# A change to a kernel

A Trainium2 kernel in raw Bass. Each change is traced through the code before it is run; then its result is given, and at the end why.

## The inputs

From the reference program:

~~~python
kernel_name = 'mk_recurrent_d1_jaxref_r8_f9bd36'
~~~

The reference program's inputs, by name, type and shape:

~~~text
L0_attn_x: float32 [1, 2048, 128]
L0_attn_w_qkv: float32 [3072, 128]
L0_attn_w_fproj: float32 [64, 32]
L0_attn_b_fproj: float32 [64]
L0_attn_w_out: float32 [128, 1024]
L0_attn_b_out: float32 [128]
L0_ffn_router_w: float32 [128, 64]
L0_ffn_router_b: float32 [64]
L0_ffn_w1: float32 [64, 128, 32]
L0_ffn_b1: float32 [64, 32]
L0_ffn_w2: float32 [64, 32, 128]
L0_ffn_b2: float32 [64, 128]
L0_ffn_sw1: float32 [2, 128, 256]
L0_ffn_sb1: float32 [2, 256]
L0_ffn_sw2: float32 [2, 256, 128]
L0_ffn_sb2: float32 [2, 128]
~~~

## The kernel

This version passes the check below. Parts that the changes do not touch are left out, as marked.

~~~python
from contextlib import ExitStack
import numpy as np
import concourse.bass as bass
from concourse import mybir
F32 = mybir.dt.float32
F32R = mybir.dt.float32r
F16 = mybir.dt.float16
U32 = mybir.dt.uint32
ALU = mybir.AluOpType
ACT = mybir.ActivationFunctionType
AX = mybir.AxisListType
RMAX = bass.bass_isa.ReduceOp.absmax
P = 128
N = 2048
D = 128
NT = N // P
H = 16
DH = 64
PAIRS = H // 2
QC = 512
NQ = N // QC
QT = QC // P
STEPS = N // (2 * P)
UNITS = 2 * NQ
PAIR_STEPS = UNITS * STEPS
PF = 4
KC = N // 512
LEAD = 3
WCOLS = 5 * DH
E = 64
TOPK = 8
HID = 2560
NB = HID // P
NBR = 2048 // P
NBS = NB - NBR
SHARED = NQ * NBS
DOWN = 3
# ... lines 38 to 40 left out
OW = 2 * DH + 1
DMA = 16
MOVES = 18
# ... lines 44 to 48 left out
def dve_low(L):
    return 512 if 2 <= L % (NQ * STEPS) < 17 else 384
# ... lines 51 to 67 left out
    return out
def head_items():
    return [(k, c) for c in range(4) for k in ("proj", "rot")] + [("v", 0), ("v", 1)]
# ... lines 71 to 76 stand in the diff
            expand, eye, out):
    ctx = ExitStack()
    with ctx:
        def sb(name, shape, dt, where=ctx):
            return where.enter_context(nc.sbuf_tensor(name, shape, dt))
        def sem(name):
            return ctx.enter_context(nc.semaphore(name))
        gate = sb("gate", [P, NT, D], F32)
# ... lines 85 to 87 left out
        sin_sb = sb("sin_sb", [P, N], F32)
        fenc = sb("fenc", [P, N], F32)
        eye_sb = sb("eye_sb", [P, P], F32)
# ... lines 91 to 96 stand in the diff
        mv = sb("mv", [P, NT, 2], F32, early)
        rs = sb("rs", [P, 4, NT], F32, early)
        wf_sb = sb("wf_sb", [32, P], F32, early)
        bf_sb = sb("bf_sb", [P, 1], F32, early)
        rw_sb = sb("rw_sb", [P, E], F32, early)
# ... lines 102 to 110 stand in the diff
        ex = sb("ex", [P, NBR, P], F32R, early)
        w1_hi = sb("w1_hi", [P, HID], F32R, early)
        w1_lo = sb("w1_lo", [P, HID], F32R, early)
        b1_sb = sb("b1_sb", [P, NB], F32, early)
        w2_hi = sb("w2_hi", [P, HID], F32R, early)
        w2_lo = sb("w2_lo", [P, HID], F32R, early)
        b2_sb = sb("b2_sb", [P, D], F32, early)
        b2_hi = sb("b2_hi", [P, D], F32R, early)
        b2_lo = sb("b2_lo", [P, D], F32R, early)
        sb2_sb = sb("sb2_sb", [P, 2], F32, early)
        sb2_sum = sb("sb2_sum", [P, 1], F32, early)
        with ExitStack() as over:
# ... lines 123 to 151 stand in the diff
        pl = sb("pl", [P, 4, 2 * QC], F16)
        max_p = sb("max_p", [P, 2, QT, KC], F32)
        max_n = sb("max_n", [P, 2, QT], F32)
# ... lines 155 to 160 left out
        s_acc = sb("s_acc", [P, NT, D], F32)
        ps_s = ctx.enter_context(nc.psum_tensor("ps_s", [P, 2, 2, 512], F32))
        with ExitStack() as over:
            ps_y = over.enter_context(nc.psum_tensor("ps_y", [P, N], F32))
        ps_a = ctx.enter_context(nc.psum_tensor("ps_a", [P, 2, 512], F32))
# ... lines 166 to 171 stand in the diff
        var_ready, std_ready = sem("var_ready"), sem("std_ready")
# ... lines 173 to 179 stand in the diff
        logit_ready, shifted, exps = sem("logit_ready"), sem("shifted"), sem("exps")
        cw_tok, cw_turned, cw_high, cw_ready = sem("cw_tok"), sem("cw_turned"), sem("cw_high"), sem("cw_ready")
        h_ready, c_ready, sil_ready = sem("h_ready"), sem("c_ready"), sem("sil_ready")
        hid_ready, y_done = sem("hid_ready"), sem("y_done")
        high_shared, high_routed, low_ready = sem("high_shared"), sem("high_routed"), sem("low_ready")
        gate_sil, gate_turned, gate_done = sem("gate_sil"), sem("gate_turned"), sem("gate_done")
        w_loaded, w_high, w_split = sem("w_loaded"), sem("w_high"), sem("w_split")
        wo_loaded = sem("wo_loaded")
        aux_ready, aux_free = sem("aux_ready"), sem("aux_free")
        v_high = sem("v_high")
        rope_a, rope_sum, hi_done, lo_done = sem("rope_a"), sem("rope_sum"), sem("hi_done"), sem("lo_done")
        moved, max_ready, max_high, max_rows = sem("moved"), sem("max_ready"), sem("max_high"), sem("max_rows")
        s_ready, probs_ready = sem("s_ready"), sem("probs_ready")
        pl_dve, pl_pool = sem("pl_dve"), sem("pl_pool")
# ... lines 194 to 221 stand in the diff
                for dst, src, p0 in ((qm1[a][0:DH, c], qk_hi, 0), (qm1[a][DH:P, c], qk_lo, 0),
                                     (km1[a][0:DH, c], qk_hi, DH), (km1[a][DH:P, c], qk_hi, DH),
                                     (qm2[a][0:DH, c], qk_hi, 0), (km2[a][0:DH, c], qk_lo, DH)):
                    sp.dma_start(dst.bitcast(F32), src[p0:p0 + DH, c].bitcast(F32)).then_inc(moved, DMA)
# ... lines 226 to 273 left out
            sp.wait_ge(stored, NQ * DMA)
        @block.tensor
        def _(pe):
            mm = nc.tensor.matmul
            def mm3(dst, s_hi, s_lo, m_hi, m_lo, start=True, stop=True):
# ... lines 279 to 374 stand in the diff
                if k >= 2:
                    pe.wait_ge(aux_free, k - 1 + AP * g)
                if kind == "max":
                    _, U, qt, kc = it
                    a, qc = (U // NQ) % 2, U % NQ
                    if qc == 0 and qt == 0 and kc == 0:
                        pe.wait_ge(moved, DMA * MOVES * (U // NQ + 1) + 2 * DMA * MOVES * g)
                    q0 = qc * QC + qt * P
                    last = mm(dst, qm1[a][:, q0:q0 + P], km1[a][:, kc * 512:(kc + 1) * 512], start=True, stop=True)
                elif kind == "turn_max":
                    U = it[1]
                    pe.wait_ge(max_ready, U + 1 + UNITS * g)
                    last = mm(ps_a[0:QT, bank, 0:P], max_n[:, U % 2, :], eye_sb[:], start=True, stop=True)
                elif kind in ("proj", "rot"):
                    if it == ("proj", 0):
                        pe.wait_ge(w_split, hn + 1)
                    w = slice(0, P) if kind == "proj" else slice(P, 2 * P)
                    t = slice(it[1] * 512, (it[1] + 1) * 512)
                    last = mm3(dst, w_hi[:, w], w_lo[:, w], xh16[:, t], xl16[:, t])
                elif kind == "v":
                    for i in range(8):
                        t = slice((8 * it[1] + i) * P, (8 * it[1] + i + 1) * P)
                        last = mm3(dst[:, i * DH:(i + 1) * DH], xh16[:, t], xl16[:, t], w_hi[:, 2 * P:], w_lo[:, 2 * P:])
                elif kind == "turn_o":
                    pe.wait_ge(o_ready, NQ + it[1] + 1 + UNITS * g)
                    for i in range(QT):
                        last = nc.tensor.transpose(dst[:, i * P:(i + 1) * P], o_sb[:, QT * it[1] + i, :], eye_sb[:])
                else:
                    pe.wait_ge(aux_free, turned + AP * g)
                    pe.wait_ge(wo_loaded, wo_count)
# ... lines 405 to 410 stand in the diff
                if L % STEPS == 0 and i == 0:
                    if qc == 0:
                        pe.wait_ge(moved, DMA * MOVES * (U // NQ + 1) + 2 * DMA * MOVES * g)
                    pe.wait_ge(max_rows, 2 * DMA * (U + 1) + 2 * DMA * UNITS * g)
                if L >= 2 and i == 0:
                    pe.wait_ge(probs_ready, L - 1 + PAIR_STEPS * g)
                q = slice(qc * QC, (qc + 1) * QC)
                kt = slice((2 * (L % STEPS) + i) * P, (2 * (L % STEPS) + i + 1) * P)
                mm(ps_s[:, L % 2, i, :], km1[a][:, kt], qm1[a][:, q], start=True, stop=False)
                last = mm(ps_s[:, L % 2, i, :], km2[a][0:DH + 2, kt], qm2[a][0:DH + 2, q], start=False, stop=True)
                if i == 1:
                    last.then_inc(s_ready, 1)
# ... lines 423 to 446 left out
            def unit(U, g, k, last):
                turned = 0
                for s in range(STEPS):
                    L = U * STEPS + s
# ... lines 451 to 454 left out
                    for what, step, i in parts:
                        what(step, i, g)
                        if n < len(work) and (what is scores or (what is times_v and i in (2, 5))):
                            aux(work[n], k, g, U // NQ + 1 + 2 * g, DMA * (g + 1), turned)
                            k, n = k + 1, n + 1
                            if work[n - 1][0] == "turn_o":
# ... lines 461 to 474 stand in the diff
                for U in range(1, UNITS + 1):
                    kk = unit(U, g, kk, False)
            for U in range(1, UNITS):
                k = unit(U, PAIRS - 1, k, True)
            for it in (("turn_o", NQ - 1), ("out_proj", NQ - 1)):
                aux(it, k, PAIRS - 1, 0, DMA * PAIRS, k)
                k += 1
        @block.scalar
# ... lines 483 to 504 stand in the diff
                    act.wait_ge(low_ready, n - 3)
                nc.scalar.activation(hid[:, j % 4, :], ps_s[:, j % 2, 0, :], ACT.Silu, bias=b1_sb[:, j:j + 1])\
                    .then_inc(sil_ready, 1)
            def high_hidden(j, n):
                act.wait_ge(sil_ready, n + 1)
                if not (isinstance(n, int) and n < 4):
                    act.wait_ge(y_done, n - 3)
                nc.scalar.activation(hid_hi[:, j % 4, :], hid[:, j % 4, :], ACT.Copy).then_inc(high_shared, 1)
            def silu_gate(tc):
                act.wait_ge(y_done, tc * NBR + (SHARED + NBR))
                if not (isinstance(tc, int) and tc == 0):
# ... lines 516 to 521 stand in the diff
            with act.Fori(0, NQ - 1) as t:
                for i in range(NBS):
                    silu(NBR + i, t * NBS + (NBS + i))
                    high_hidden(NBR + i, t * NBS + (NBS + i))
# ... lines 526 to 536 stand in the diff
                act.wait_ge(s_ready, L + 1 + PAIR_STEPS * g)
                if L >= PF:
                    act.wait_ge(pl_dve, L - PF + 1 + PAIR_STEPS * g)
                    act.wait_ge(pl_pool, L - PF + 1 + PAIR_STEPS * g)
                if L >= 4:
                    act.wait_ge(pv_done, L - 3 + PAIR_STEPS * g)
                nc.scalar.activation(pf[:, L % PF, :].rearrange("p (i q) -> p i q", i=2), ps_s[:, L % 2, :, :],
# ... lines 544 to 554 stand in the diff
                                     ps_o[:].rearrange("p b (i c) -> p b i c", i=2)[:, :, :, 0:OW],
                                     ACT.Copy).then_inc(acc_copied, 1)
            def unit(U, g, last):
                for s in range(STEPS):
                    L = U * STEPS + s
                    if s == 0 and not (isinstance(g, int) and U + UNITS * g == 0):
                        take_sums(U, g)
                    if not (last and L + LEAD >= PAIR_STEPS):
                        exp_step(L + LEAD, g)
# ... lines 564 to 571 stand in the diff
            with act.Fori(0, PAIRS - 1) as g:
                for U in range(1, UNITS + 1):
                    unit(U, g, False)
# ... lines 575 to 578 left out
        def _(dve):
            V = nc.vector
            seq = [0]
            def link(ins):
                seq[0] += 1
                ins.then_inc(dve_seq, 1)
                dve.wait_ge(dve_seq, seq[0])
# ... lines 586 to 609 left out
            V.tensor_tensor(rw_lo[:], rw_sb[:], rw_hi[:].bitcast(F32), ALU.subtract).then_inc(rw_split, 1)
            dve.wait_ge(b2_high, 1)
            V.tensor_tensor(b2_lo[:], b2_sb[:], b2_hi[:].bitcast(F32), ALU.subtract).then_inc(b2_split, 1)
            for c in range(4):
                t = slice(c * 512, (c + 1) * 512)
# ... lines 615 to 620 stand in the diff
            for b in range(2):
                ins = V.tensor_tensor(logit[:, 8 * b:8 * b + 8, :], ps_s[:, b, 1, :].rearrange("p (t e) -> p t e", t=8),
                                      rb_sb[:].unsqueeze(1).to_broadcast([P, 8, E]), ALU.add)
            link(ins)
# ... lines 625 to 630 stand in the diff
            link(V.tensor_tensor(prob[:], prob[:], rstat[:, 2, :].unsqueeze(2).to_broadcast([P, NT, E]), ALU.mult))
            for i in range(NT):
                ins = V.max(top[:, i, :], prob[:, i, :])
# ... lines 634 to 641 left out
            for i in range(2):
                ins = V.tensor_tensor(cwt[:, :, i, :], logit[:], rstat[:, 4, :].unsqueeze(2).to_broadcast([P, NT, E]), ALU.mult)
            ins.then_inc(cw_tok, 1)
            for c in range(4):
                dve.wait_ge(cw_turned, c + 1)
                t = slice(c * 512, (c + 1) * 512)
# ... lines 648 to 695 stand in the diff
                dve.wait_ge(aux_ready, k + 1 + AP * g)
                if kind == "max":
                    _, U, qt, kc = it
                    V.tensor_reduce(max_p[:, U % 2, qt, kc:kc + 1], src, AX.X, ALU.max).then_inc(aux_free, 1)
                elif kind == "turn_max":
# ... lines 701 to 703 left out
                    src = ps_a[0:QT, k % 2, 0:P]
# ... lines 705 to 718 left out
                elif kind == "v":
                    src = src.rearrange("p (t d) -> p t d", t=8)
# ... lines 721 to 723 left out
                    V.tensor_tensor(v_sb[vpar][:, t, DH + 1:OW], src, v_sb[vpar][:, t, 0:DH], ALU.subtract).then_inc(aux_free, 1)
                elif kind == "turn_o":
                    V.tensor_copy(ot_sb[:], src).then_inc(aux_free, 1)
                else:
# ... lines 728 to 733 stand in the diff
            def unit(U, g, k, last):
                hd = U // NQ
                hn = hd + 1 + 2 * g
                for s in range(STEPS):
                    L = U * STEPS + s
# ... lines 739 to 748 left out
                    if not work and not (last and Ln >= PAIR_STEPS):
                        low_probs(Ln, g)
                    if s == 1 and not (isinstance(g, int) and U + UNITS * g == 0):
                        take_rec(U, g)
# ... lines 753 to 768 stand in the diff
                for U in range(1, UNITS + 1):
                    kk = unit(U, g, kk, False)
            for U in range(1, UNITS):
# ... lines 772 to 778 left out
            for c in range(NQ):
# ... lines 780 to 782 left out
                                            op0=ALU.mult, op1=ALU.add))
                link(V.tensor_tensor(s_acc[:, t, :], s_acc[:, t, :], gate[:, t, :], ALU.mult))
                V.tensor_tensor(o_sb[:, t, :], s_acc[:, t, :], x_again[:, t, :], ALU.add).then_inc(fin, 1)
# ... lines 786 to 798 stand in the diff
                    low_hidden(i)
# ... lines 800 to 809 stand in the diff
                pool.wait_ge(const_ready, 2 * a + 1)
                G.memset(v_sb[a][:, :, DH:DH + 1], 1.0).then_inc(const_ready, 1)
                pool.wait_ge(const_ready, 2 * a + 2)
            def rope_add(c, hn, k):
                pool.wait_ge(aux_free, k)
# ... lines 815 to 824 stand in the diff
                G.tensor_tensor(pl[:, L % 4, c], pf[:, L % PF, c], ph[:, L % 4, c], ALU.subtract).then_inc(pl_pool, 1)
            def add_parts(U, g):
                pool.wait_ge(acc_copied, U + UNITS * g)
# ... lines 828 to 835 left out
            def unit(U, g, k, last):
                hd = U // NQ
                hn = hd + 1 + 2 * g
                prep = not (last and hd % 2 == 1)
                rot_k = 0
                for s in range(STEPS):
                    L = U * STEPS + s
# ... lines 843 to 853 left out
                        low_part(ROT_AT.index(sl - 3), hn)
                    if s == 1 and post:
                        add_parts(U, g)
# ... lines 857 to 868 stand in the diff
            with pool.Fori(0, PAIRS - 1) as g:
                kk = k
                for U in range(1, UNITS + 1):
# ... lines 872 to 876 left out
def constants():
# ... lines 878 to 884 left out
    four = np.concatenate([np.sin(ff), np.cos(ff)], axis=1).T.astype(np.float32)
# ... lines 886 to 899 left out
    w_head = _np.concatenate([w[0], w[1], w[0][:, swap], w[1][:, swap], w[2]], axis=1).transpose(0, 2, 1)
    w1 = _np.concatenate([i["ffn_w1"].transpose(1, 0, 2).reshape(D, -1), i["ffn_sw1"].transpose(1, 0, 2).reshape(D, -1)], axis=1)
    b1 = _np.concatenate([i["ffn_b1"].reshape(-1), i["ffn_sb1"].reshape(-1)]).reshape(NB, P).T
    w2 = _np.concatenate([i["ffn_w2"].reshape(-1, D), i["ffn_sw2"].reshape(-1, D)]).reshape(NB, P, D).transpose(1, 0, 2).reshape(P, HID)
    wf = i["attn_w_fproj"].T
    bf = i["attn_b_fproj"][:, None]
# ... lines 906 to 911 left out
        "rb": _np.tile(i["ffn_router_b"], (P, 1)), "w1": w1, "b1": b1, "w2": w2,
# ... lines 913 to 921 left out
~~~

## The check

Each version is built for the chip and then run in the instruction-level simulator with its race detector on. The run must end, and the outputs must be finite and agree with the reference within bounds. A version can fail by a data race, a semaphore race, a deadlock, NaN or inf, wrong values, a read of memory that it has not written, or a refusal by the build. The simulator fills memory that was never written with NaN and refuses most reads of bytes that still belong to an earlier tile. The race detector takes semaphore waits and drains, with what follows from them, as order. Queue order serves between TensorE's matmuls and transposes, except in the row-tile case below; on another engine it does not order a compute instruction's write after an earlier compute instruction's read, whatever the distance. It also counts as data races, when nothing orders them, two engines on one PSUM bank and 32-partition quadrant, reads included; two matmuls from different row tiles of one tiling mode into one bank and quadrant; and two Pool instructions in which different Q7 cores both read or both write the same 16 partitions, the cores being counted from each operand's start partition. A wait on an engine's compute instruction covers its earlier compute instructions. Most reads of SBUF or PSUM bytes last written under another tensor's name are refused, padding included.

## Change 1, to the kernel above

~~~diff
--- before.py
+++ after.py
@@ -71,6 +71,7 @@
 def max_items(U):
     return [("max", U, i // KC, i % KC) for i in range(QT * KC)]
 PRE = head_items() + max_items(0) + [("turn_max", 0)] + max_items(1)[:2 * (STEPS - MAX_AT)]
+FIRST = PRE.index(("turn_max", 0)) + 4
 A1 = len(PRE) + sum(len(items(0, s, False)) for s in range(STEPS))
 AP = sum(len(items(U, s, False)) for U in range(1, UNITS + 1) for s in range(STEPS))
 def program(nc, x, w_head, wqkv_all, wf, bf, four, cos, sin, w_out, b_out, rw, rb, w1, b1, w2, b2, sb2,
@@ -91,6 +92,19 @@
         bout_sb = sb("bout_sb", [P, D], F32)
         wmax = sb("wmax", [P, 4], F32)
         early = ExitStack()
+        with ExitStack() as over:
+            four_sb = sb("four_sb", [32, N], F32, over)
+        cwt = sb("cwt", [P, NT, 2, E], F32, early)
+        logit = sb("logit", [P, NT, E], F32, early)
+        prob = sb("prob", [P, NT, E], F32, early)
+        rest = sb("rest", [P, NT, E], F32, early)
+        with ExitStack() as over:
+            xn = sb("xn", [P, NT, D], F32, over)
+            w1_sb = sb("w1_sb", [P, HID], F32, over)
+            w2_sb = sb("w2_sb", [P, HID], F32, over)
+        wqkv_sb = sb("wqkv_sb", [P, 3 * H * DH], F32, early)
+        hid_hi = sb("hid_hi", [P, 4, 512], F32R, early)
+        hid_lo = sb("hid_lo", [P, 4, 512], F32R, early)
         x_hi = sb("x_hi", [P, N], F32R, early)
         x_lo = sb("x_lo", [P, N], F32R, early)
         stats = sb("stats", [P, NT, 6], F32, early)
@@ -102,9 +116,6 @@
         rw_hi = sb("rw_hi", [P, E], F32R, early)
         rw_lo = sb("rw_lo", [P, E], F32R, early)
         rb_sb = sb("rb_sb", [P, E], F32, early)
-        logit = sb("logit", [P, NT, E], F32, early)
-        prob = sb("prob", [P, NT, E], F32, early)
-        rest = sb("rest", [P, NT, E], F32, early)
         top = sb("top", [P, NT, TOPK], F32, early)
         rstat = sb("rstat", [P, 5, NT], F32, early)
         cw = sb("cw", [P, N], F32R, early)
@@ -123,29 +134,19 @@
             ex_in = sb("ex_in", [P, NBR, P], F32, over)
         hid = sb("hid", [P, 4, 512], F32, early)
         gate_t = sb("gate_t", [P, 512], F32, early)
-        with ExitStack() as over:
-            four_sb = sb("four_sb", [32, N], F32, over)
-        cwt = sb("cwt", [P, NT, 2, E], F32, early)
-        with ExitStack() as over:
-            xn = sb("xn", [P, NT, D], F32, over)
-            w1_sb = sb("w1_sb", [P, HID], F32, over)
-            w2_sb = sb("w2_sb", [P, HID], F32, over)
-        hid_hi = sb("hid_hi", [P, 4, 512], F32R, early)
-        hid_lo = sb("hid_lo", [P, 4, 512], F32R, early)
-        wqkv_sb = sb("wqkv_sb", [P, 3 * H * DH], F32, early)
         early.close()
+        turn1 = sb("turn1", [P, 2, 512], F32)
+        turn2 = sb("turn2", [P, 2, 512], F32)
+        qk_hi = sb("qk_hi", [P, N], F32R)
+        qk_lo = sb("qk_lo", [P, N], F32R)
+        w_in = sb("w_in", [P, WCOLS], F32)
+        w_hi = sb("w_hi", [P, WCOLS], F16)
+        w_lo = sb("w_lo", [P, WCOLS], F16)
         qm1 = [sb(f"qm1_{a}", [P, N], F32R) for a in range(2)]
         km1 = [sb(f"km1_{a}", [P, N], F32R) for a in range(2)]
         qm2 = [sb(f"qm2_{a}", [P, N], F32R) for a in range(2)]
         km2 = [sb(f"km2_{a}", [P, N], F32R) for a in range(2)]
-        turn1 = sb("turn1", [P, 2, 512], F32)
-        turn2 = sb("turn2", [P, 2, 512], F32)
-        qk_hi = sb("qk_hi", [P, N], F32R)
-        qk_lo = sb("qk_lo", [P, N], F32R)
         v_sb = [sb(f"v_{a}", [P, NT, VW], F16) for a in range(2)]
-        w_in = sb("w_in", [P, WCOLS], F32)
-        w_hi = sb("w_hi", [P, WCOLS], F16)
-        w_lo = sb("w_lo", [P, WCOLS], F16)
         wo_sb = sb("wo_sb", [P, D], F32)
         pf = sb("pf", [P, PF, 2 * QC], F32)
         ph = sb("ph", [P, 4, 2 * QC], F16)
@@ -166,6 +167,7 @@
         ps_o = ctx.enter_context(nc.psum_tensor("ps_o", [P, 2, 512], F32))
         ld_again = sem("ld_again")
         ld_x = [sem(f"ld_x{c}") for c in range(4)]
+        ld_four = sem("ld_four")
         ld_eye, ld_small, ld_w1, ld_w2, ld_ex = sem("ld_eye"), sem("ld_small"), sem("ld_w1"), sem("ld_w2"), sem("ld_ex")
         ld_pos, ld_wqkv = sem("ld_pos"), sem("ld_wqkv")
         dve_seq = sem("dve_seq")
@@ -173,7 +175,7 @@
         xn_ready, xt_ready = sem("xn_ready"), sem("xt_ready")
         x_high, x_split = sem("x_high"), sem("x_split")
         rw_high, rw_split, b2_high, b2_split = sem("rw_high"), sem("rw_split"), sem("b2_high"), sem("b2_split")
-        mlp_high, mlp_split = sem("mlp_high"), sem("mlp_split")
+        mlp_high, w1_split, w2_split = sem("mlp_high"), sem("w1_split"), sem("w2_split")
         ex_ready = sem("ex_ready")
         fenc_ready, fenc_done = sem("fenc_ready"), sem("fenc_done")
         wmax_ready, wvall_ready = sem("wmax_ready"), sem("wvall_ready")
@@ -194,28 +196,31 @@
         pv_done, acc_copied = sem("pv_done"), sem("acc_copied")
         rec_ready, osum_ready, o_ready = sem("rec_ready"), sem("osum_ready"), sem("o_ready")
         const_ready, fin, stored = sem("const_ready"), sem("fin"), sem("stored")
-        SMALL = 8
+        SMALL = 5
         x_again = pf[:, 0:2, :].rearrange("p a (t d) -> p (a t) d", d=D)
         out_v = out[0].rearrange("(t p) d -> p t d", p=P)
         block = ctx.enter_context(nc.Block())
         @block.sync
         def _(sp):
+            for dst, src in ((wf_sb, wf), (bf_sb, bf), (four_sb, four)):
+                sp.dma_start(dst[:], src).then_inc(ld_four, DMA)
             x_v = x[0].rearrange("(t p) d -> p t d", p=P)
             for c in range(4):
                 sp.dma_start(gate[:, 4 * c:4 * c + 4, :], x_v[:, 4 * c:4 * c + 4, :]).then_inc(ld_x[c], DMA)
             sp.dma_start(eye_sb[:], eye).then_inc(ld_eye, DMA)
-            for dst, src in ((rw_sb, rw), (rb_sb, rb), (wf_sb, wf), (bf_sb, bf), (four_sb, four), (b1_sb, b1),
-                             (b2_sb, b2), (sb2_sb, sb2)):
+            for dst, src in ((rw_sb, rw), (rb_sb, rb), (b1_sb, b1), (b2_sb, b2), (sb2_sb, sb2)):
                 sp.dma_start(dst[:], src).then_inc(ld_small, DMA)
             sp.dma_start(w1_sb[:], w1).then_inc(ld_w1, DMA)
             sp.dma_start(w2_sb[:], w2).then_inc(ld_w2, DMA)
             sp.dma_start(ex_in[:], expand).then_inc(ld_ex, DMA)
             for dst, src in ((cos_sb, cos), (sin_sb, sin), (bout_sb, b_out)):
                 sp.dma_start(dst[:], src).then_inc(ld_pos, DMA)
-            sp.wait_ge(mlp_split, 2)
+            sp.wait_ge(w1_split, 1)
             sp.dma_start(wqkv_sb[:], wqkv_all).then_inc(ld_wqkv, DMA)
+            sp.wait_ge(wmax_ready, 1)
+            sp.wait_ge(cw_turned, 4)
+            sp.dma_start(w_in[:], w_head[0]).then_inc(w_loaded, DMA)
             sp.wait_ge(gate_done, 4)
-            sp.dma_start(w_in[:], w_head[0]).then_inc(w_loaded, DMA)
             def move(first, end, a, chunks):
                 sp.wait_ge(lo_done, chunks + end)
                 c = slice(first * 512, end * 512)
@@ -279,96 +284,6 @@
                 mm(dst, s_hi, m_hi, start=start, stop=False)
                 mm(dst, s_lo, m_hi, start=False, stop=False)
                 return mm(dst, s_hi, m_lo, start=False, stop=stop)
-            pe.wait_ge(ld_eye, DMA)
-            for c in range(4):
-                pe.wait_ge(xn_ready, c + 1)
-                for i in range(4):
-                    last = nc.tensor.transpose(ps_y[:, c * 512 + i * P:c * 512 + (i + 1) * P], xn[:, 4 * c + i, :], eye_sb[:])
-                last.then_inc(xt_ready, 1)
-            pe.wait_ge(rw_split, 1)
-            for i in range(NT):
-                if i % 4 == 0:
-                    pe.wait_ge(x_split, i // 4 + 1)
-                dst = ps_s[:, i // 8, 1, (i % 8) * E:(i % 8 + 1) * E]
-                t = slice(i * P, (i + 1) * P)
-                mm3(dst, x_hi[:, t], x_lo[:, t], rw_hi[:], rw_lo[:], stop=False)
-                last = mm(dst, x_lo[:, t], rw_lo[:], start=False, stop=True)
-            last.then_inc(logit_ready, 1)
-            pe.wait_ge(ld_small, SMALL * DMA)
-            for c in range(4):
-                mm(ps_y[:, c * 512:(c + 1) * 512], wf_sb[:], four_sb[:, c * 512:(c + 1) * 512], start=True, stop=True)\
-                    .then_inc(fenc_ready, 1)
-            def up(tc, j, n):
-                if not (isinstance(n, int) and n < 2):
-                    pe.wait_ge(sil_ready, n - 1)
-                c = slice(j * P, (j + 1) * P)
-                tok = bass.ts(tc, 512)
-                mm3(ps_s[:, j % 2, 0, :], w1_hi[:, c], w1_lo[:, c], x_hi[:, tok], x_lo[:, tok]).then_inc(h_ready, 1)
-                if j < NBR:
-                    if not (isinstance(n, int) and n < SHARED + 2):
-                        pe.wait_ge(hid_ready, n - (SHARED + 1))
-                    mm(ps_s[:, j % 2, 1, :], ex[:, j, :], cw[:, tok], start=True, stop=True).then_inc(c_ready, 1)
-            def down(tc, j, n):
-                if isinstance(n, int) and n < SHARED and n % NBS == 0:
-                    pe.wait_ge(fenc_done, n // NBS + 1)
-                pe.wait_ge(low_ready, n + 1)
-                c = slice(j * P, (j + 1) * P)
-                mm3(ps_y[:, bass.ts(tc, 512)], w2_hi[:, c], w2_lo[:, c], hid_hi[:, j % 4, :], hid_lo[:, j % 4, :],
-                    start=(j == NBR), stop=(j == NBR - 1)).then_inc(y_done, 1)
-            def down_b2(tc):
-                mm(ps_y[:, bass.ts(tc, 512)], b2_hi[:], cw[:, bass.ts(tc, 512)], start=False, stop=False)
-                mm(ps_y[:, bass.ts(tc, 512)], b2_lo[:], cw[:, bass.ts(tc, 512)], start=False, stop=False)
-            def turn_gate(tc):
-                pe.wait_ge(gate_sil, tc + 1)
-                for i in range(4):
-                    last = mm(ps_y[:, bass.ds(tc * 512 + i * P, P)], gate_t[:, i * P:(i + 1) * P], eye_sb[:], start=True, stop=True)
-                last.then_inc(gate_turned, 1)
-            pe.wait_ge(mlp_split, 2)
-            pe.wait_ge(fenc_done, 4)
-            for i in range(NBS):
-                up(0, NBR + i, i)
-                if i >= DOWN:
-                    down(0, NBR + i - DOWN, i - DOWN)
-            with pe.Fori(0, NQ - 1) as t:
-                for i in range(NBS):
-                    up(t + 1, NBR + i, t * NBS + (NBS + i))
-                    if i < DOWN:
-                        down(t, NB - DOWN + i, t * NBS + (NBS + i - DOWN))
-                    else:
-                        down(t + 1, NBR + i - DOWN, t * NBS + (NBS + i - DOWN))
-            pe.wait_ge(cw_tok, 1)
-            for c in range(4):
-                if c >= 2:
-                    pe.wait_ge(cw_ready, c - 1)
-                for i in range(4):
-                    last = nc.tensor.transpose(ps_s[:, c % 2, 1, i * P:(i + 1) * P], cwt[:, 4 * c + i, :, :], eye_sb[:])
-                last.then_inc(cw_turned, 1)
-            pe.wait_ge(cw_ready, 4)
-            pe.wait_ge(ex_ready, 1)
-            pe.wait_ge(b2_split, 1)
-            for j in range(NBR):
-                up(0, j, SHARED + j)
-                if j < DOWN:
-                    down(NQ - 1, NB - DOWN + j, SHARED - DOWN + j)
-                else:
-                    if j == DOWN:
-                        down_b2(0)
-                    down(0, j - DOWN, SHARED + j - DOWN)
-            with pe.Fori(0, NQ - 1) as t:
-                for j in range(NBR):
-                    up(t + 1, j, t * NBR + (SHARED + NBR + j))
-                    if j < DOWN:
-                        down(t, NBR - DOWN + j, t * NBR + (SHARED + NBR + j - DOWN))
-                    else:
-                        if j == DOWN:
-                            down_b2(t + 1)
-                        down(t + 1, j - DOWN, t * NBR + (SHARED + NBR + j - DOWN))
-                    if j == 6:
-                        turn_gate(t)
-            for j in range(NBR - DOWN, NBR):
-                down(NQ - 1, j, SHARED + (NQ - 1) * NBR + j)
-            turn_gate(NQ - 1)
-            pe.wait_ge(gate_done, 4)
             def aux(it, k, g, hn, wo_count, turned):
                 kind, bank = it[0], k % 2
                 dst = ps_a[:, bank, :]
@@ -405,6 +320,106 @@
                     for i in range(QT):
                         last = mm(dst[:, i * P:(i + 1) * P], ot_sb[:, i * P:(i + 1) * P], wo_sb[:], start=True, stop=True)
                 last.then_inc(aux_ready, 1)
+            pe.wait_ge(ld_four, 3 * DMA)
+            for c in range(4):
+                mm(ps_s[:, c // 2, c % 2, :], wf_sb[:], four_sb[:, c * 512:(c + 1) * 512], start=True, stop=True)\
+                    .then_inc(fenc_ready, 1)
+            pe.wait_ge(ld_eye, DMA)
+            for c in range(4):
+                pe.wait_ge(xn_ready, c + 1)
+                for i in range(4):
+                    last = nc.tensor.transpose(ps_y[:, c * 512 + i * P:c * 512 + (i + 1) * P], xn[:, 4 * c + i, :], eye_sb[:])
+                last.then_inc(xt_ready, 1)
+            pe.wait_ge(rw_split, 1)
+            pe.wait_ge(fenc_done, 4)
+            for i in range(NT):
+                if i % 4 == 0:
+                    pe.wait_ge(x_split, i // 4 + 1)
+                dst = ps_s[:, i // 8, 1, (i % 8) * E:(i % 8 + 1) * E]
+                t = slice(i * P, (i + 1) * P)
+                mm3(dst, x_hi[:, t], x_lo[:, t], rw_hi[:], rw_lo[:], stop=False)
+                last = mm(dst, x_lo[:, t], rw_lo[:], start=False, stop=True)
+            last.then_inc(logit_ready, 1)
+            def up(tc, j, n):
+                if not (isinstance(n, int) and n < 2):
+                    pe.wait_ge(sil_ready, n - 1)
+                c = slice(j * P, (j + 1) * P)
+                tok = bass.ts(tc, 512)
+                mm3(ps_s[:, j % 2, 0, :], w1_hi[:, c], w1_lo[:, c], x_hi[:, tok], x_lo[:, tok]).then_inc(h_ready, 1)
+                if j < NBR:
+                    if not (isinstance(n, int) and n < SHARED + 2):
+                        pe.wait_ge(hid_ready, n - (SHARED + 1))
+                    mm(ps_s[:, j % 2, 1, :], ex[:, j, :], cw[:, tok], start=True, stop=True).then_inc(c_ready, 1)
+            def down(tc, j, n):
+                pe.wait_ge(low_ready, n + 1)
+                c = slice(j * P, (j + 1) * P)
+                mm3(ps_y[:, bass.ts(tc, 512)], w2_hi[:, c], w2_lo[:, c], hid_hi[:, j % 4, :], hid_lo[:, j % 4, :],
+                    start=(j == NBR), stop=(j == NBR - 1)).then_inc(y_done, 1)
+            def down_b2(tc):
+                mm(ps_y[:, bass.ts(tc, 512)], b2_hi[:], cw[:, bass.ts(tc, 512)], start=False, stop=False)
+                mm(ps_y[:, bass.ts(tc, 512)], b2_lo[:], cw[:, bass.ts(tc, 512)], start=False, stop=False)
+            def turn_gate(tc):
+                pe.wait_ge(gate_sil, tc + 1)
+                for i in range(4):
+                    last = mm(ps_y[:, bass.ds(tc * 512 + i * P, P)], gate_t[:, i * P:(i + 1) * P], eye_sb[:], start=True, stop=True)
+                last.then_inc(gate_turned, 1)
+            pe.wait_ge(w1_split, 1)
+            for i in range(NBS):
+                up(0, NBR + i, i)
+                if i >= DOWN:
+                    down(0, NBR + i - DOWN, i - DOWN)
+            def shared_chunk(t):
+                for i in range(NBS):
+                    up(t + 1, NBR + i, t * NBS + (NBS + i))
+                    if i < DOWN:
+                        down(t, NB - DOWN + i, t * NBS + (NBS + i - DOWN))
+                    else:
+                        down(t + 1, NBR + i - DOWN, t * NBS + (NBS + i - DOWN))
+                    if isinstance(t, int):
+                        turn_weights(i)
+            def turn_weights(c):
+                pe.wait_ge(cw_tok, 1)
+                if c >= 2:
+                    pe.wait_ge(cw_ready, c - 1)
+                for i in range(4):
+                    last = nc.tensor.transpose(ps_s[:, c % 2, 1, i * P:(i + 1) * P], cwt[:, 4 * c + i, :, :], eye_sb[:])
+                last.then_inc(cw_turned, 1)
+            with pe.Fori(0, NQ - 2) as t:
+                shared_chunk(t)
+            shared_chunk(NQ - 2)
+            pe.wait_ge(cw_ready, 4)
+            pe.wait_ge(ex_ready, 1)
+            pe.wait_ge(b2_split, 1)
+            for j in range(NBR):
+                up(0, j, SHARED + j)
+                if j < DOWN:
+                    down(NQ - 1, NB - DOWN + j, SHARED - DOWN + j)
+                else:
+                    if j == DOWN:
+                        down_b2(0)
+                    down(0, j - DOWN, SHARED + j - DOWN)
+            def routed_chunk(t):
+                for j in range(NBR):
+                    up(t + 1, j, t * NBR + (SHARED + NBR + j))
+                    if j < DOWN:
+                        down(t, NBR - DOWN + j, t * NBR + (SHARED + NBR + j - DOWN))
+                    else:
+                        if j == DOWN:
+                            down_b2(t + 1)
+                        down(t + 1, j - DOWN, t * NBR + (SHARED + NBR + j - DOWN))
+                    if j == 6:
+                        turn_gate(t)
+                    if isinstance(t, int) and j % 2 == 1:
+                        if j == 1:
+                            pe.wait_ge(gate_done, 2)
+                        aux(PRE[j // 2], j // 2, 0, 0, 0, 0)
+            with pe.Fori(0, NQ - 2) as t:
+                routed_chunk(t)
+            routed_chunk(NQ - 2)
+            for j in range(NBR - DOWN, NBR):
+                down(NQ - 1, j, SHARED + (NQ - 1) * NBR + j)
+            turn_gate(NQ - 1)
+            pe.wait_ge(gate_done, 4)
             def scores(L, i, g):
                 U = L // STEPS
                 a, qc = (U // NQ) % 2, U % NQ
@@ -461,14 +476,14 @@
                                 turned = k
                     assert n == len(work)
                 return k
-            k = 0
-            for it in PRE:
-                aux(it, k, 0, 0, 0, 0)
-                k += 1
-            pe.wait_ge(const_ready, 4)
-            for L in range(LEAD):
-                scores(L, 0, 0)
-                scores(L, 1, 0)
+            for k in range(8, len(PRE)):
+                aux(PRE[k], k, 0, 0, 0, 0)
+                if k == FIRST:
+                    pe.wait_ge(const_ready, 4)
+                if k in (FIRST, FIRST + 3, FIRST + 6):
+                    scores((k - FIRST) // 3, 0, 0)
+                    scores((k - FIRST) // 3, 1, 0)
+            k = len(PRE)
             k = unit(0, 0, k, False)
             with pe.Fori(0, PAIRS - 1) as g:
                 kk = k
@@ -483,22 +498,27 @@
         def _(act):
             act.wait_ge(var_ready, 1)
             nc.scalar.activation(rs[:, 1, :], rs[:, 0, :], ACT.Sqrt).then_inc(std_ready, 1)
-            act.wait_ge(ld_w1, DMA)
-            nc.scalar.activation(w1_hi[:], w1_sb[:], ACT.Copy).then_inc(mlp_high, 1)
-            act.wait_ge(ld_w2, DMA)
-            nc.scalar.activation(w2_hi[:], w2_sb[:], ACT.Copy).then_inc(mlp_high, 1)
+            act.wait_ge(ld_four, 3 * DMA)
+            for c in range(4):
+                act.wait_ge(fenc_ready, c + 1)
+                nc.scalar.activation(fenc[:, c * 512:(c + 1) * 512], ps_s[:, c // 2, c % 2, :], ACT.Identity,
+                                     bias=bf_sb[:, 0:1]).then_inc(fenc_done, 1)
             for c in range(4):
                 act.wait_ge(xt_ready, c + 1)
                 t = slice(c * 512, (c + 1) * 512)
                 nc.scalar.activation(x_hi[:, t], ps_y[:, t], ACT.Copy).then_inc(x_high, 1)
                 nc.scalar.activation(xh16[:, t], ps_y[:, t], ACT.Copy).then_inc(x_high, 1)
-            act.wait_ge(ld_small, SMALL * DMA)
-            for c in range(4):
-                act.wait_ge(fenc_ready, c + 1)
-                nc.scalar.activation(fenc[:, c * 512:(c + 1) * 512], ps_y[:, c * 512:(c + 1) * 512], ACT.Identity,
-                                     bias=bf_sb[:, 0:1]).then_inc(fenc_done, 1)
+            act.wait_ge(ld_w1, DMA)
+            nc.scalar.activation(w1_hi[:], w1_sb[:], ACT.Copy).then_inc(mlp_high, 1)
+            act.wait_ge(ld_w2, DMA)
+            nc.scalar.activation(w2_hi[:], w2_sb[:], ACT.Copy).then_inc(mlp_high, 1)
             act.wait_ge(shifted, 1)
             nc.scalar.activation(prob[:], logit[:], ACT.Exp).then_inc(exps, 1)
+            def high_part(c, hn, first):
+                if c == 0 and not first:
+                    act.wait_ge(moved, DMA * MOVES * hn)
+                act.wait_ge(rope_sum, 4 * hn + c + 1)
+                nc.scalar.activation(qk_hi[:, c * 512:(c + 1) * 512], turn1[:, c % 2, :], ACT.Copy).then_inc(hi_done, 1)
             def silu(j, n):
                 act.wait_ge(h_ready, n + 1)
                 if not (isinstance(n, int) and n < 4):
@@ -516,6 +536,8 @@
                     act.wait_ge(gate_turned, tc)
                 nc.scalar.activation(gate_t[:], ps_y[:, bass.ts(tc, 512)], ACT.Silu, bias=sb2_sum[:, 0:1]).then_inc(gate_sil, 1)
             act.wait_ge(ex_ready, 1)
+            act.wait_ge(ld_small, SMALL * DMA)
+            act.wait_ge(w2_split, 1)
             for i in range(NBS):
                 silu(NBR + i, i)
                 high_hidden(NBR + i, i)
@@ -526,11 +548,17 @@
             act.wait_ge(b2_split, 1)
             for j in range(NBR):
                 silu(j, SHARED + j)
-            with act.Fori(0, NQ - 1) as t:
+            def routed_chunk(t):
                 for j in range(NBR):
                     silu(j, t * NBR + (SHARED + NBR + j))
                     if j == 4:
                         silu_gate(t)
+                    if isinstance(t, int) and j in (5, 9, 13):
+                        high_part(j // 4 - 1, 0, True)
+            with act.Fori(0, NQ - 2) as t:
+                routed_chunk(t)
+            routed_chunk(NQ - 2)
+            high_part(3, 0, True)
             silu_gate(NQ - 1)
             act.wait_ge(gate_done, 4)
             def exp_step(L, g):
@@ -544,11 +572,6 @@
                                      ACT.Exp, scale=SCALE)
                 nc.scalar.activation(ph[:, L % 4, :].rearrange("p (i q) -> p i q", i=2), ps_s[:, L % 2, :, :],
                                      ACT.Exp, scale=SCALE).then_inc(probs_ready, 1)
-            def high_part(c, hn, first):
-                if c == 0 and not first:
-                    act.wait_ge(moved, DMA * MOVES * hn)
-                act.wait_ge(rope_sum, 4 * hn + c + 1)
-                nc.scalar.activation(qk_hi[:, c * 512:(c + 1) * 512], turn1[:, c % 2, :], ACT.Copy).then_inc(hi_done, 1)
             def take_sums(U, g):
                 act.wait_ge(pv_done, STEPS * U + PAIR_STEPS * g)
                 nc.scalar.activation(o_raw[:, (U - 1) % 2, :, :].rearrange("p (b i) c -> p b i c", b=2),
@@ -564,8 +587,6 @@
                     sl = STEPS * (U % NQ) + s
                     if sl - 2 in ROT_AT and not (last and U // NQ == 1):
                         high_part(ROT_AT.index(sl - 2), U // NQ + 1 + 2 * g, False)
-            for c in range(4):
-                high_part(c, 0, True)
             for L in range(LEAD):
                 exp_step(L, 0)
             unit(0, 0, False)
@@ -615,6 +636,8 @@
                 dve.wait_ge(x_high, 2 * c + 2)
                 V.tensor_tensor(x_lo[:, t], ps_y[:, t], x_hi[:, t].bitcast(F32), ALU.subtract)
                 V.tensor_tensor(xl16[:, t], ps_y[:, t], xh16[:, t], ALU.subtract).then_inc(x_split, 1)
+            dve.wait_ge(mlp_high, 1)
+            V.tensor_tensor(w1_lo[:], w1_sb[:], w1_hi[:].bitcast(F32), ALU.subtract).then_inc(w1_split, 1)
             dve.wait_ge(ld_ex, DMA)
             V.tensor_copy(ex[:], ex_in[:]).then_inc(ex_ready, 1)
             dve.wait_ge(logit_ready, 1)
@@ -625,6 +648,8 @@
             link(V.tensor_reduce(rstat[:, 0, :], logit[:], AX.X, ALU.max))
             V.tensor_tensor(logit[:], logit[:], rstat[:, 0, :].unsqueeze(2).to_broadcast([P, NT, E]), ALU.subtract)\
                 .then_inc(shifted, 1)
+            dve.wait_ge(ld_wqkv, DMA)
+            V.tensor_reduce(wmax[:, 0:1], wqkv_sb[:], AX.X, ALU.max, apply_absolute_value=True).then_inc(wmax_ready, 1)
             dve.wait_ge(exps, 1)
             link(V.tensor_reduce(rstat[:, 1, :], prob[:], AX.X, ALU.add))
             link(V.reciprocal(rstat[:, 2, :], rstat[:, 1, :]))
@@ -648,48 +673,12 @@
                 V.tensor_copy(cw[:, t], ps_s[:, c % 2, 1, :]).then_inc(cw_high, 1)
                 dve.wait_ge(cw_high, c + 1)
                 V.tensor_tensor(cw[E:, t], ps_s[E:, c % 2, 1, :], cw[E:, t].bitcast(F32), ALU.subtract).then_inc(cw_ready, 1)
-            dve.wait_ge(ld_wqkv, DMA)
-            V.tensor_reduce(wmax[:, 0:1], wqkv_sb[:], AX.X, ALU.max, apply_absolute_value=True).then_inc(wmax_ready, 1)
-            def weigh(j, n):
-                m = n - SHARED
-                dve.wait_ge(sil_ready, n + 1)
-                dve.wait_ge(c_ready, m + 1)
-                V.tensor_tensor(hid[:, j % 4, :], ps_s[:, j % 2, 1, :], hid[:, j % 4, :], ALU.mult).then_inc(hid_ready, 1)
-                dve.wait_ge(hid_ready, m + 1)
-                dve.wait_ge(y_done, n - 3)
-                V.tensor_copy(hid_hi[:, j % 4, :], hid[:, j % 4, :]).then_inc(high_routed, 1)
-            def keep_gate(tc):
-                dve.wait_ge(gate_turned, tc + 1)
-                V.tensor_copy(gate[:, bass.ts(tc, 4), :], ps_y[:, bass.ts(tc, 512)].rearrange("p (t d) -> p t d", t=4))\
-                    .then_inc(gate_done, 1)
-            for j in range(NBR):
-                weigh(j, SHARED + j)
-            with dve.Fori(0, NQ - 1) as t:
-                for j in range(NBR):
-                    weigh(j, t * NBR + (SHARED + NBR + j))
-                    if j == 7:
-                        keep_gate(t)
-            keep_gate(NQ - 1)
-            dve.wait_ge(gate_done, 4)
-            dve.wait_ge(ld_pos, 3 * DMA)
-            dve.wait_ge(wvall_ready, 1)
-            link(V.tensor_scalar(wmax[:, 2:3], wmax[:, 1:2], 2.0 ** -100, None, ALU.max))
-            link(V.tensor_single_scalar(wmax[:, 2:3].bitcast(U32), wmax[:, 2:3].bitcast(U32), 0x7F800000, ALU.bitwise_and))
-            link(V.reciprocal(wmax[:, 3:4], wmax[:, 2:3]))
-            link(V.memset(s_acc[:], 0.0))
             def split_weights(hn):
                 dve.wait_ge(w_loaded, DMA * (hn + 1))
                 V.tensor_scalar(w_hi[:], w_in[:], wmax[:, 3:4], None, ALU.mult).then_inc(w_high, 1)
                 dve.wait_ge(w_high, hn + 1)
                 V.scalar_tensor_tensor(out=w_lo[:], in0=w_in[:], scalar=wmax[:, 3:4], in1=w_hi[:],
                                        op0=ALU.mult, op1=ALU.subtract).then_inc(w_split, 1)
-            def combine_max(U, g, k):
-                dve.wait_ge(aux_free, k)
-                V.tensor_reduce(max_n[:, U % 2, :], max_p[:, U % 2, :, :], AX.X, ALU.max, negate=True).then_inc(max_ready, 1)
-            def low_probs(L, g):
-                dve.wait_ge(probs_ready, L + 1 + PAIR_STEPS * g)
-                c = slice(0, dve_low(L))
-                V.tensor_tensor(pl[:, L % 4, c], pf[:, L % PF, c], ph[:, L % 4, c], ALU.subtract).then_inc(pl_dve, 1)
             def aux(it, k, g, hn, first, vpar):
                 kind = it[0]
                 src = ps_a[:, k % 2, :]
@@ -728,6 +717,53 @@
                     t = slice(QT * it[1], QT * it[1] + QT)
                     V.tensor_tensor(s_acc[:, t, :], src.rearrange("p (t d) -> p t d", t=QT), s_acc[:, t, :], ALU.add)\
                         .then_inc(aux_free, 1)
+            def rope_add(c):
+                dve.wait_ge(aux_free, 2 * c + 2)
+                dve.wait_ge(fenc_done, 4)
+                V.tensor_tensor(turn2[:, c % 2, :], turn2[:, c % 2, :], fenc[:, c * 512:(c + 1) * 512], ALU.add).then_inc(rope_a, 1)
+                dve.wait_ge(rope_a, c + 1)
+                V.tensor_tensor(turn1[:, c % 2, :], turn1[:, c % 2, :], turn2[:, c % 2, :], ALU.add).then_inc(rope_sum, 1)
+            def weigh(j, n):
+                m = n - SHARED
+                dve.wait_ge(sil_ready, n + 1)
+                dve.wait_ge(c_ready, m + 1)
+                V.tensor_tensor(hid[:, j % 4, :], ps_s[:, j % 2, 1, :], hid[:, j % 4, :], ALU.mult).then_inc(hid_ready, 1)
+                dve.wait_ge(hid_ready, m + 1)
+                dve.wait_ge(y_done, n - 3)
+                V.tensor_copy(hid_hi[:, j % 4, :], hid[:, j % 4, :]).then_inc(high_routed, 1)
+            def keep_gate(tc):
+                dve.wait_ge(gate_turned, tc + 1)
+                V.tensor_copy(gate[:, bass.ts(tc, 4), :], ps_y[:, bass.ts(tc, 512)].rearrange("p (t d) -> p t d", t=4))\
+                    .then_inc(gate_done, 1)
+            for j in range(NBR):
+                weigh(j, SHARED + j)
+            dve.wait_ge(ld_pos, 3 * DMA)
+            dve.wait_ge(wvall_ready, 1)
+            link(V.tensor_scalar(wmax[:, 2:3], wmax[:, 1:2], 2.0 ** -100, None, ALU.max))
+            link(V.tensor_single_scalar(wmax[:, 2:3].bitcast(U32), wmax[:, 2:3].bitcast(U32), 0x7F800000, ALU.bitwise_and))
+            link(V.reciprocal(wmax[:, 3:4], wmax[:, 2:3]))
+            split_weights(0)
+            def routed_chunk(t):
+                for j in range(NBR):
+                    weigh(j, t * NBR + (SHARED + NBR + j))
+                    if j == 7:
+                        keep_gate(t)
+                    if isinstance(t, int) and j % 2 == 1:
+                        aux(PRE[j // 2], j // 2, 0, 0, True, 0)
+                        if j % 4 == 3:
+                            rope_add(j // 4)
+            with dve.Fori(0, NQ - 2) as t:
+                routed_chunk(t)
+            routed_chunk(NQ - 2)
+            keep_gate(NQ - 1)
+            dve.wait_ge(gate_done, 4)
+            def combine_max(U, g, k):
+                dve.wait_ge(aux_free, k)
+                V.tensor_reduce(max_n[:, U % 2, :], max_p[:, U % 2, :, :], AX.X, ALU.max, negate=True).then_inc(max_ready, 1)
+            def low_probs(L, g):
+                dve.wait_ge(probs_ready, L + 1 + PAIR_STEPS * g)
+                c = slice(0, dve_low(L))
+                V.tensor_tensor(pl[:, L % 4, c], pf[:, L % PF, c], ph[:, L % 4, c], ALU.subtract).then_inc(pl_dve, 1)
             def take_rec(U, g):
                 dve.wait_ge(acc_copied, U + UNITS * g)
                 V.reciprocal(o_rec[:, (U - 1) % 2, :], o_raw[:, (U - 1) % 2, :, DH]).then_inc(rec_ready, 1)
@@ -753,16 +789,17 @@
                     if sl == SPLIT_AT and not last:
                         split_weights(hn + 1)
                 return k
-            split_weights(0)
-            k = 0
-            for it in PRE:
-                aux(it, k, 0, 0, True, 0)
-                k += 1
-                if it == ("max", 0, QT - 1, KC - 1):
-                    combine_max(0, 0, k)
-            split_weights(1)
-            for L in range(LEAD - 1):
-                low_probs(L, 0)
+            for k in range(8, len(PRE)):
+                aux(PRE[k], k, 0, 0, True, 0)
+                if PRE[k] == ("v", 1):
+                    link(V.memset(s_acc[:], 0.0))
+                    split_weights(1)
+                if PRE[k] == ("max", 0, QT - 1, KC - 1):
+                    combine_max(0, 0, k + 1)
+                if k == FIRST + 5:
+                    low_probs(0, 0)
+            low_probs(1, 0)
+            k = len(PRE)
             k = unit(0, 0, k, False)
             with dve.Fori(0, PAIRS - 1) as g:
                 kk = k
@@ -786,13 +823,12 @@
         @block.gpsimd
         def _(pool):
             G = nc.gpsimd
-            for i, (lo, w, hi) in enumerate(((w1_lo, w1_sb, w1_hi), (w2_lo, w2_sb, w2_hi))):
-                pool.wait_ge(mlp_high, i + 1)
-                G.tensor_tensor(lo[:], w[:], hi[:].bitcast(F32), ALU.subtract).then_inc(mlp_split, 1)
+            pool.wait_ge(mlp_high, 2)
+            G.tensor_tensor(w2_lo[:], w2_sb[:], w2_hi[:].bitcast(F32), ALU.subtract).then_inc(w2_split, 1)
             def low_hidden(j):
                 G.tensor_tensor(hid_lo[:, j % 4, :], hid[:, j % 4, :], hid_hi[:, j % 4, :].bitcast(F32), ALU.subtract)\
                     .then_inc(low_ready, 1)
-            pool.wait_ge(mlp_split, 2)
+            pool.wait_ge(w2_split, 1)
             with pool.Fori(0, NQ) as t:
                 for i in range(NBS):
                     pool.wait_ge(high_shared, t * NBS + (i + 1))
@@ -800,10 +836,21 @@
             pool.wait_ge(wmax_ready, 1)
             G.partition_all_reduce(wmax[:, 1:2], wmax[:, 0:1], P, RMAX).then_inc(wvall_ready, 1)
             pool.wait_ge(wvall_ready, 1)
-            with pool.Fori(0, NQ) as t:
+            def low_part(c, hn):
+                pool.wait_ge(hi_done, 4 * hn + c + 1)
+                G.tensor_tensor(qk_lo[:, c * 512:(c + 1) * 512], turn1[:, c % 2, :],
+                                qk_hi[:, c * 512:(c + 1) * 512].bitcast(F32), ALU.subtract).then_inc(lo_done, 1)
+            with pool.Fori(0, NQ - 1) as t:
                 for j in range(NBR):
                     pool.wait_ge(high_routed, t * NBR + (j + 1))
                     low_hidden(j)
+            for j in range(NBR):
+                pool.wait_ge(high_routed, (NQ - 1) * NBR + j + 1)
+                low_hidden(j)
+                if j in (6, 10, 14):
+                    low_part(j // 4 - 1, 0)
+            low_part(3, 0)
+            pool.wait_ge(lo_done, 4)
             pool.wait_ge(gate_done, 4)
             for a in range(2):
                 G.memset(km2[a][DH:DH + 2, :].bitcast(F32), 1.0).then_inc(const_ready, 1)
@@ -815,10 +862,6 @@
                 G.tensor_tensor(turn2[:, c % 2, :], turn2[:, c % 2, :], fenc[:, c * 512:(c + 1) * 512], ALU.add).then_inc(rope_a, 1)
                 pool.wait_ge(rope_a, 4 * hn + c + 1)
                 G.tensor_tensor(turn1[:, c % 2, :], turn1[:, c % 2, :], turn2[:, c % 2, :], ALU.add).then_inc(rope_sum, 1)
-            def low_part(c, hn):
-                pool.wait_ge(hi_done, 4 * hn + c + 1)
-                G.tensor_tensor(qk_lo[:, c * 512:(c + 1) * 512], turn1[:, c % 2, :],
-                                qk_hi[:, c * 512:(c + 1) * 512].bitcast(F32), ALU.subtract).then_inc(lo_done, 1)
             def low_probs(L, g):
                 pool.wait_ge(probs_ready, L + 1 + PAIR_STEPS * g)
                 c = slice(dve_low(L), 2 * QC)
@@ -857,12 +900,7 @@
                     if s == 2 and post:
                         normalise(U, g)
                 return k
-            k = 0
-            for it in PRE:
-                k += 1
-                if it[0] == "rot":
-                    rope_add(it[1], 0, k)
-                    low_part(it[1], 0)
+            k = len(PRE)
             for L in range(LEAD - 1):
                 low_probs(L, 0)
             k = unit(0, 0, k, False)
~~~

### Trace

1. Hunks in order.
- `FIRST` = index of `("turn_max", 0)` + 4.
- The early SBUF region is reordered: `four_sb`/`cwt`, `logit`, `prob`, `rest`, then `xn`/`w1_sb`/`w2_sb` under `wqkv_sb`, `hid_hi`, `hid_lo`. In the late region `turn1`, `turn2`, `qk_hi`, `qk_lo`, `w_in`, `w_hi`, `w_lo` come first.
- Semaphores: `ld_four` is new, and `mlp_split` becomes `w1_split` and `w2_split`. `SMALL` is 5.
- SP: `wqkv_sb` waits for `w1_split`, and the first `w_in` load moves ahead of `gate_done`.
- PE: fenc goes into `ps_s`, the weight transposes into the last shared chunk, PRE items 0..7 into the last routed chunk, and scores into the PRE loop.
- ACT: fenc now comes right after the `Sqrt`, and `high_part` is interleaved. DVE: takes `w1_lo`, an early wmax, `rope_add`, and an earlier `split_weights(1)`. Pool: keeps `w2_lo` and interleaves `low_part`.

2. Early addresses, in bytes per partition from the start of the region. `four_sb` and `cwt` are 0–8K (16·2·64·4 = 8192). `logit` is 8–12K, `prob` 12–16K, `rest` 16–20K. `xn` is 20–28K, `w1_sb` 28–38K, `w2_sb` 38–48K. Over those lie `wqkv_sb` 20–32K (12288), `hid_hi` 32–40K and `hid_lo` 40–48K. Both groups total 28 KiB, so the peak does not grow.

3. Late addresses: `turn1` 0–4K, `turn2` 4–8K, `qk_hi` 8–16K, `qk_lo` 16–24K. `w_in` takes 1280 B from 24K and `w_hi` and `w_lo` 640 B each, ending at 26.5K. The qm and km tensors follow. So the names used before `gate_done` 4 cover only `four_sb`, `cwt`, `logit`, `prob`, `rest` and the first 6.5K of `xn` and of `wqkv_sb`.

4. Does `wqkv_sb` land while `xn` or `w1_sb` is read? SP waits for `w1_split` 1. DVE raises it after `mlp_high` 1 (ACT's read of `w1_sb`) and after every `x_high` wait, which follows all four `xt_ready` transposes of `xn`. Ordered.

5. `hid_hi` covers parts of `w1_sb` and `w2_sb`. ACT waits for `ex_ready`, later on DVE than `w1_lo`, and for `w2_split`, Pool's read of `w2_sb`, which itself follows ACT's copy by `mlp_high` 2. `hid_lo` is written by Pool behind `pool.wait_ge(w2_split, 1)`.

6. PE no longer waits for the w2 split before `down`. Can it read `w2_hi` or `w2_lo` early? `pe.wait_ge(low_ready, n + 1)` needs Pool's `low_hidden`, which comes after `w2_split`. The removed fenc wait in `down` guarded `ps_y`; fenc now sits in `ps_s`, and the router matmuls wait for `fenc_done` 4 before reusing it. `ps_y` readers are covered by `x_split` 4. `four_sb` to `cwt`: DVE has passed `logit_ready`, later on PE than the fenc matmuls. Bias `bf_sb` is under `ld_four` 48, and `b1_sb` under the new `ld_small` wait.

7. Early `w_in`: DVE's reduce of `wqkv_sb` raises `wmax_ready`, SP waits for it, loads, and DVE waits for `w_loaded` 16 before writing `w_hi` and `w_lo` over the same old bytes. That loop through SP orders DVE's write after its own read. `wvall_ready` comes from Pool between its shared and routed loops, and DVE needs it only after 16 `weigh` calls. No cycle.

8. PSUM: `ps_a` reuses banks of `ps_y` chunks 0 and 1. In `routed_chunk(2)` PE works on chunks 2 and 3, and at j = 1 waits for `gate_done` 2. `keep_gate(0)` and `keep_gate(1)` run in DVE trips t = 0 and 1 at j = 7, fed by PE `turn_gate` at j = 6, so 2 is reached. ACT's reads of those chunks precede `gate_sil` and therefore the turn. No bank is shared.

9. Could the interleaving lock up? Take t = 2. PE emits items 0 and 1 at j = 1 and 3; DVE consumes them and gives `rope_sum` 1. ACT after silu(5) runs `high_part(0)`; Pool after `low_hidden(6)` runs `low_part(0)`. DVE `weigh(6)` needs none of that. Item 3 at j = 7 gives `rope_sum` 2, ACT j = 9, Pool j = 10. Item 4 overwrites `turn1[:, 0]` at j = 9, after Pool's j = 6 step; item 6 at j = 13, after Pool's j = 10. Item 7 at j = 15 gives `rope_sum` 4 for the tails. PE's wait for item 4 is `aux_free` 3, reached at DVE j = 5. silu(9) needs `low_ready` only through j = 5. All acyclic.

10. Is `turn1` protected from item 4? The DVE wait in the proj branch is in left-out lines, so it cannot be confirmed on the page. With a `lo_done` wait there, the chain `rope_sum`, `hi_done`, `lo_done` also orders `turn2`'s reuse. On first use, `turn1` and `turn2` follow `cw_turned` 4, the last read of `cwt`. `qk_hi` follows `rope_sum`, later on DVE than all `logit` and `prob` work; `qk_lo` follows `hi_done`.

11. Counts: DVE gives `rope_a` and `rope_sum` 4 each, matching Pool's `4 * hn + c + 1` from hn = 1. `turn_weights(i)` runs i = 0..3 since NBS = 20 − 16 = 4. Pool's last chunk waits 48 + j + 1.

12. After `gate_done` 4: PE runs k from 8. PRE has 10 head items, 16 max items, `turn_max` at 26, so `FIRST` = 30 and scores come at 30, 33 and 36. All three need len(PRE) ≥ 37, hence MAX_AT ≤ 3; its value is left out. Scores(2) needs `probs_ready` 1, from scores(0). DVE `low_probs(0)` at k = 35 needs the same. Neither closes a cycle: aux 36 needs `aux_free` 35, met by items 0..34.

13. `split_weights(1)` after `("v", 1)`: `aux_ready` 10 covers PE's last reads of head 0's `w_hi` and `w_lo`. It waits for `w_loaded` 32, whose SP position is left out; a load placed behind the max rows would block DVE, but no printed line shows that. The new DVE adds have fp32 SBUF operands, legal there.

14. Weighing: no printed line shows a fault. The riskiest access is PE's write of `ps_a` over `ps_y` in the routed phase, closed by `pe.wait_ge(gate_done, 2)`; next is early `w_in` over `wqkv_sb`, closed by `sp.wait_ge(wmax_ready, 1)`. A residual hang risk rests on the unseen SP order and MAX_AT. The forecast is that it should pass.

Verdict before the run: it passes the check (chance of passing: 80 in 100).

### Result

The version passed the check.

## Why change 1 passed

A near version failed with a data race:

~~~text
RaceCondition: Serialization hazard (Pool instruction with Q7 core 4 writing SBUF partitions 64-79 then Pool instruction with Q7 core 0 writing SBUF partitions 64-79): the earlier instruction is Pool instruction #95 and engine Pool is only synchronized with Pool instructions through #94 when the current instruction issues; two Q7 cores both reading, or both writing, the same 16 SBUF partitions at the same time can corrupt data and hang the Pool engine (seen on trn2 hardware). Make the Pool engine wait for the earlier instruction's completion before it issues the current one.
Earlier instruction:
[cut]
~~~

From that version to this one:

~~~diff
--- before.py
+++ after.py
@@ -851,4 +851,5 @@
                     low_part(j // 4 - 1, 0)
             low_part(3, 0)
+            pool.wait_ge(lo_done, 4)
             pool.wait_ge(gate_done, 4)
             for a in range(2):
~~~

The break could most easily come on Pool, where `low_part(3, 0)` now stands before `G.memset(km2[a][DH:DH + 2, :].bitcast(F32), 1.0)`. `low_part` writes `qk_lo` from partition 0, so core 4 writes 64-79. The memset's operand starts at `DH` = 64, so its core 0 serves that same group. The buffers differ; the hazard is two cores on the same 16 partitions.

The deciding rule is the check's and the message's: such Pool instructions need Pool itself to wait for the earlier one. The Trainium skill's GPSIMD Engine Reference likewise says consecutive Pool instructions are no barrier between Q7 cores.

`pool.wait_ge(gate_done, 4)` cannot serve. It covers the last `low_hidden`, through `low_ready`, PE's last `down`, `gate_sil`, `turn_gate` and `keep_gate`, but nothing printed in that chain waits for `lo_done` 4. The near version, differing only by the absent `pool.wait_ge(lo_done, 4)`, failed with core 4 then core 0 writing 64-79, Pool synchronized only through #94. The pair is likely `low_part(3, 0)` as #95 and the first memset. Four `low_part` calls raise `lo_done` to 4, so the added wait closes it.

In the kernel before the change, `low_part` came after the memsets, and `gate_done` covered the `low_hidden` before them. The chip was not run.

The trace in hindsight. The forecast was right, but the riskiest pair was missed. Step 14 rested the verdict on steps 7 and 8, the early `w_in` load and the banks; no step looked at `low_part(3, 0)` beside the memset at partition 64, and step 1 did not list the added `pool.wait_ge(lo_done, 4)`. Step 11 closed only semaphore counts there.

Recounted against the code, one clause is false. Step 9 says that DVE `weigh(6)` needs none of the work on ACT and Pool, but `weigh(6)` waits for the `sil_ready` of `silu(6)`, which ACT runs after `high_part(0, 0, True)`. That call needs only `rope_sum` 1, given by DVE at j = 3, so the order is still acyclic and the step's conclusion stands. Step 10 rested on the left-out `proj` branch, step 12 on the unprinted `MAX_AT`, and step 13 on the left-out SP position of the second `w_in` load. The pass settles these in the simulator: no race was reported on `turn1`, and neither the scores placement nor `split_weights(1)` hung.

To carry over. When a Pool instruction is moved next to one whose operand starts at another partition, map the Q7 cores from each operand's start and look for a Pool wait that covers the earlier instruction, directly or through a chain, or an explicit drain, even if the two write different tensors.
